# Reordered software pipelines: the expert loop's transpose stage, and the attention loop's score, weigh, look-ahead and deferred block-finish work

A Trainium2 kernel in raw Bass, reviewed for correctness before it was run.

## The reference

~~~python
import numpy as np
import jax
import jax.numpy as jnp
def _softmax(x, axis=-1):
    return jax.nn.softmax(x, axis=axis)
def _gelu(x):
    return jax.nn.gelu(x, approximate=True)
def _silu(x):
    return jax.nn.silu(x)
def _sigmoid(x):
    return jax.nn.sigmoid(x)
def _layernorm(x, axis=-1, eps=1e-05):
    m = jnp.mean(x, axis=axis, keepdims=True)
    v = jnp.var(x, axis=axis, keepdims=True)
    return (x - m) / jnp.sqrt(v + eps)
def _scatter_add(tgt, idx, src, axis=0):
    return tgt.at[idx].add(src)
def _segment_sum(src, seg, n):
    return jax.ops.segment_sum(src, seg, n)
kernel_name = 'mk_macaron_d1_jaxref_r4_f051a0'
def setup_inputs(seed: int=0):
    np.random.seed(seed)
    _w = jnp.asarray
    def _L0_attn_setup():
        import jax, jax.numpy as jnp
        import numpy as np
        B, T, D = (2, 512, 512)
        QH, KVH = (16, 4)
        HD = D // QH
        def rotate_half(x):
            d = x.shape[-1] // 2
            return jnp.concatenate([-x[..., d:], x[..., :d]], axis=-1)
        def rope_tables(head_dim, seq_len, theta=10000.0):
            freqs = 1.0 / theta ** (jnp.arange(0, head_dim, 2, dtype=jnp.float32) / head_dim)
            t = jnp.arange(seq_len, dtype=jnp.float32)
            ang = t[:, None] * freqs[None, :]
            cos = jnp.tile(jnp.cos(ang), (1, 2))
            sin = jnp.tile(jnp.sin(ang), (1, 2))
            return (cos, sin)
        def apply_rope(x, cos, sin):
            c = cos[None, None, :, :]
            s = sin[None, None, :, :]
            return x * c + rotate_half(x) * s
        key = jax.random.key(seed)
        kx, kq, kk, kv, ko = jax.random.split(key, 5)
        scale = D ** (-0.5)
        return {'x': jax.random.normal(kx, (B, T, D), dtype=jnp.float32), 'wq': jax.random.normal(kq, (D, D), dtype=jnp.float32) * scale, 'wk': jax.random.normal(kk, (D, KVH * HD), dtype=jnp.float32) * scale, 'wv': jax.random.normal(kv, (D, KVH * HD), dtype=jnp.float32) * scale, 'wo': jax.random.normal(ko, (D, D), dtype=jnp.float32) * scale}
    _L0_attn_in = _L0_attn_setup()
    def _L0_ffn_setup():
        import jax, jax.numpy as jnp
        import numpy as np
        N_EXPERTS = 8
        TOP_K = 2
        D_MODEL = 512
        D_FF = 256
        BATCH, SEQ = (2, 512)
        def _trunc_normal(key, shape, fan_in):
            std = jnp.sqrt(1.0 / 3.0) / jnp.sqrt(float(fan_in))
            return jax.random.truncated_normal(key, -2.0, 2.0, shape, dtype=jnp.float32) * std
        key = jax.random.key(seed)
        kx, kr, k1, k2, k3 = jax.random.split(key, 5)
        x = jax.random.normal(kx, (BATCH, SEQ, D_MODEL), dtype=jnp.float32)
        router_w = jax.random.uniform(kr, (N_EXPERTS, D_MODEL), dtype=jnp.float32, minval=-1.0, maxval=1.0) / jnp.sqrt(float(D_MODEL))
        w1 = _trunc_normal(k1, (N_EXPERTS, D_MODEL, D_FF), D_MODEL)
        w2 = _trunc_normal(k2, (N_EXPERTS, D_MODEL, D_FF), D_MODEL)
        w3 = _trunc_normal(k3, (N_EXPERTS, D_FF, D_MODEL), D_FF)
        return {'x': x, 'router_w': router_w, 'w1': w1, 'w2': w2, 'w3': w3}
    _L0_ffn_in = _L0_ffn_setup()
    _d = {'L0_attn_x': _L0_attn_in['x'], 'L0_attn_wq': _L0_attn_in['wq'], 'L0_attn_wk': _L0_attn_in['wk'], 'L0_attn_wv': _L0_attn_in['wv'], 'L0_attn_wo': _L0_attn_in['wo'], 'L0_ffn_router_w': _L0_ffn_in['router_w'], 'L0_ffn_w1': _L0_ffn_in['w1'], 'L0_ffn_w2': _L0_ffn_in['w2'], 'L0_ffn_w3': _L0_ffn_in['w3']}
    _x0 = _d['L0_attn_x']
    _d['L0_attn_x'] = jax.random.normal(jax.random.fold_in(jax.random.key(seed), 1), (1, 2048, 512), dtype=_x0.dtype)
    del _x0
    return _d
def reference(L0_attn_x, L0_attn_wq, L0_attn_wk, L0_attn_wv, L0_attn_wo, L0_ffn_router_w, L0_ffn_w1, L0_ffn_w2, L0_ffn_w3):
    def _L0_attn_ref(x, wq, wk, wv, wo):
        import jax, jax.numpy as jnp
        import numpy as np
        B, T, D = (2, 512, 512)
        QH, KVH = (16, 4)
        HD = D // QH
        def rotate_half(x):
            d = x.shape[-1] // 2
            return jnp.concatenate([-x[..., d:], x[..., :d]], axis=-1)
        def rope_tables(head_dim, seq_len, theta=10000.0):
            freqs = 1.0 / theta ** (jnp.arange(0, head_dim, 2, dtype=jnp.float32) / head_dim)
            t = jnp.arange(seq_len, dtype=jnp.float32)
            ang = t[:, None] * freqs[None, :]
            cos = jnp.tile(jnp.cos(ang), (1, 2))
            sin = jnp.tile(jnp.sin(ang), (1, 2))
            return (cos, sin)
        def apply_rope(x, cos, sin):
            c = cos[None, None, :, :]
            s = sin[None, None, :, :]
            return x * c + rotate_half(x) * s
        b, t, d = x.shape
        cos, sin = rope_tables(HD, t)
        q = (x @ wq).reshape(b, t, QH, HD).transpose(0, 2, 1, 3)
        k = (x @ wk).reshape(b, t, KVH, HD).transpose(0, 2, 1, 3)
        v = (x @ wv).reshape(b, t, KVH, HD).transpose(0, 2, 1, 3)
        q = apply_rope(q, cos, sin)
        k = apply_rope(k, cos, sin)
        g = QH // KVH
        k = jnp.repeat(k, g, axis=1)
        v = jnp.repeat(v, g, axis=1)
        attn = jnp.einsum('bhqd,bhkd->bhqk', q, k) / np.sqrt(HD)
        mask = jnp.triu(jnp.ones((t, t), dtype=bool), k=1)
        attn = jnp.where(mask[None, None], -jnp.inf, attn)
        attn = jax.nn.softmax(attn, axis=-1)
        out = jnp.einsum('bhqk,bhkd->bhqd', attn, v)
        out = out.transpose(0, 2, 1, 3).reshape(b, t, d)
        return out @ wo
    def _L0_ffn_ref(x, router_w, w1, w2, w3):
        import jax, jax.numpy as jnp
        import numpy as np
        N_EXPERTS = 8
        TOP_K = 2
        D_MODEL = 512
        D_FF = 256
        BATCH, SEQ = (2, 512)
        def _trunc_normal(key, shape, fan_in):
            std = jnp.sqrt(1.0 / 3.0) / jnp.sqrt(float(fan_in))
            return jax.random.truncated_normal(key, -2.0, 2.0, shape, dtype=jnp.float32) * std
        B, S, D = x.shape
        xf = x.reshape(-1, D)
        n_tokens = xf.shape[0]
        logits = xf @ router_w.T
        topk_vals, topk_idx = jax.lax.top_k(logits, TOP_K)
        topk_weights = jax.nn.softmax(topk_vals, axis=-1)
        gate = jax.nn.silu(jnp.einsum('nd,edf->enf', xf, w1))
        value = jnp.einsum('nd,edf->enf', xf, w2)
        expert_out = jnp.einsum('enf,efd->end', gate * value, w3)
        tok = jnp.arange(n_tokens)[:, None]
        selected = expert_out[topk_idx, tok]
        out = jnp.sum(selected * topk_weights[..., None], axis=1)
        return out.reshape(B, S, D)
    x = L0_attn_x
    x = x + 0.5 * _L0_ffn_ref(_layernorm(x, axis=-1), L0_ffn_router_w, L0_ffn_w1, L0_ffn_w2, L0_ffn_w3)
    x = x + _L0_attn_ref(_layernorm(x, axis=-1), L0_attn_wq, L0_attn_wk, L0_attn_wv, L0_attn_wo)
    x = x + 0.5 * _L0_ffn_ref(_layernorm(x, axis=-1), L0_ffn_router_w, L0_ffn_w1, L0_ffn_w2, L0_ffn_w3)
    return x
_drawn_inputs = setup_inputs
def setup_inputs(seed=0):
    import zlib
    import numpy as np
    out = dict(_drawn_inputs(seed))
    spreads = {}
    factors = {}
    for name, (base, spread) in spreads.items():
        noise = np.random.default_rng([zlib.crc32(name.encode()), seed]).standard_normal(out[name].shape)
        drawn = base * np.exp(spread * noise) if base else spread * noise
        out[name] = jnp.asarray(drawn.astype(out[name].dtype))
    for name, factor in factors.items():
        out[name] = (out[name] * factor).astype(out[name].dtype)
    return out
~~~

## The kernel before

This version passed the check below.

~~~python
from contextlib import ExitStack
import concourse.bass as bass
from concourse import mybir
P = 128
T = 2048
D = 512
NT = T // P
NE = 8
FF = 256
NJ = 39
NS = NJ * P
RW = 516
QH = 16
HD = 32
KVH = 4
NB = 4
BQ = 512
F32 = mybir.dt.float32
F32R = mybir.dt.float32r
BF16 = mybir.dt.bfloat16
I32 = mybir.dt.int32
U32 = mybir.dt.uint32
ALU = mybir.AluOpType
ACT = mybir.ActivationFunctionType
AX = mybir.AxisListType
C_ID = 0
C_PAD = 128
C_IOTA = 130
C_TRI8 = C_IOTA + P
C_THR = C_TRI8 + 64
C_IOTAJ = C_THR + 16
C_TOK = C_IOTAJ + NJ * NE
CW = C_TOK + 2 * NT
CB_U = 0
CB_ONE = 128
CB_MASK = 256
CBW = 768
KB1 = 1024
BASE = 16640
Q0 = BASE
Q1 = Q0 + 32 * KB1
Q3 = Q0 + 96 * KB1
A_K = Q0 + 128 * KB1
A_V = A_K + 32 * KB1
A_T = A_V + 8 * KB1
KEEP = 225600
NG = 5
class Queue:
    def __init__(self, nc, ctx, eng, name):
        self.e = eng
        self.s = ctx.enter_context(nc.semaphore(f"s_{name}"))
        self.n = 0
        self.seen = {}
    def need(self, *marks):
        for m in marks:
            if m is not None and self.seen.get(m[0].name, 0) < m[1]:
                self.e.wait_ge(m[0], m[1])
                self.seen[m[0].name] = m[1]
    def mark(self, ins):
        self.n += 1
        ins.then_inc(self.s, 1)
        return (self.s, self.n)
class Landing:
    def __init__(self, nc, ctx, name):
        self.s = ctx.enter_context(nc.semaphore(f"d_{name}"))
        self.n = 0
    def mark(self, ins):
        self.n += 16
        ins.then_inc(self.s, 16)
        return (self.s, self.n)
class Prog:
    pass
def setup(nc, ctx):
    g = Prog()
    g.nc = nc
    g.ctx = ctx
    g.pe = Queue(nc, ctx, nc.tensor, "pe")
    g.act = Queue(nc, ctx, nc.scalar, "act")
    g.dve = Queue(nc, ctx, nc.vector, "dve")
    g.pool = Queue(nc, ctx, nc.gpsimd, "pool")
    g.sp = Queue(nc, ctx, nc.sync, "sp")
    g.bank = [ctx.enter_context(nc.psum_tensor(f"bank{i}", [P, 2, 512], F32)) for i in range(4)]
    g.land = {}
    return g
def land(g, name):
    if name not in g.land:
        g.land[name] = Landing(g.nc, g.ctx, name)
    return g.land[name]
def bk(g, i):
    return g.bank[i // 2][:, i % 2, :]
class Area:
    def __init__(self, g, at, end):
        self.g, self.at, self.end = g, at, end
    def __call__(self, name, shape, dt=F32):
        n = 2 if dt == BF16 else 4
        for d in shape[1:]:
            n *= d
        t = self.g.nc.alloc_sbuf_tensor_at(name, shape, dt, offset=self.at)
        self.at += -(-n // 32) * 32
        assert self.at <= self.end, (name, self.at, self.end)
        return t
class Banks:
    def __init__(self, ids):
        self.ids, self.free, self.n = ids, [None] * len(ids), 0
    def take(self):
        self.n = (self.n + 1) % len(self.ids)
        return self.n, self.ids[self.n], self.free[self.n]
def rstd_of(g, var_eps, sd, y, t, ready):
    dve, act, nc = g.dve, g.act, g.nc
    act.need(ready)
    m = act.mark(nc.scalar.activation(sd, var_eps, ACT.Sqrt))
    dve.need(m)
    m = dve.mark(nc.vector.reciprocal(y, sd))
    dve.need(m)
    m = dve.mark(nc.vector.tensor_tensor(t, y, y, ALU.mult))
    dve.need(m)
    m = dve.mark(nc.vector.tensor_tensor(t, t, var_eps, ALU.mult))
    dve.need(m)
    m = dve.mark(nc.vector.tensor_scalar(t, t, -0.5, 1.5, ALU.mult, ALU.add))
    dve.need(m)
    return dve.mark(nc.vector.tensor_tensor(y, y, t, ALU.mult))
class Router:
    def __init__(self, g, f, area, small, xnd, RT):
        self.g, self.f, self.xnd, self.RT = g, f, xnd, RT
        self.XN = area(f"XN{f}", [P, 4, D])
        self.xT = area(f"xT{f}", [P, 2, D])
        self.st = small(f"st{f}", [P, 4, 6])
        self.mv = small(f"mv{f}", [P, 4, 2])
        self.sm = small(f"sm{f}", [P, 4, 4])
        self.LG = small(f"LG{f}", [P, NT, NE])
        self.M8 = small(f"M8{f}", [P, NT, 8])
        self.I8 = small(f"I8{f}", [P, NT, 8], U32)
        self.m_xn = None
        self.m_store = None
        self.m_tr = [None] * NT
        self.m_xT = [None] * NT
        self.m_lg = [None] * NT
        self.m_lc = [None] * NT
        self.m_ix = [None] * NT
    def norm(self, q, x4, ready):
        g, nc, dve = self.g, self.g.nc, self.g.dve
        st, mv, sm = self.st, self.mv, self.sm
        dve.need(*ready)
        for c in range(4):
            m = dve.mark(nc.vector.bn_stats(st[:, c, :], x4[:, c, :]))
        dve.need(m)
        for c in range(4):
            m = dve.mark(nc.vector.bn_aggr(mv[:, c, :], st[:, c, :]))
        dve.need(m)
        m = dve.mark(nc.vector.tensor_scalar(sm[:, 0, :], mv[:, :, 1], 1e-5, None, ALU.add))
        m = rstd_of(g, sm[:, 0, :], sm[:, 1, :], sm[:, 2, :], sm[:, 3, :], m)
        dve.need(m, self.m_store, self.m_tr[4 * q - 1] if q else None)
        for c in range(4):
            self.m_xn = dve.mark(nc.vector.tensor_scalar(self.XN[:, c, :], x4[:, c, :], mv[:, c, 0:1],
                                                         sm[:, 2, c:c + 1], ALU.subtract, ALU.mult))
        g.sp.need(self.m_xn)
        self.m_store = land(g, f"xn{self.f}").mark(nc.sync.dma_start(
            self.xnd[512 * q:512 * q + 512, :].rearrange("(i p) d -> p i d", p=P), self.XN[:]))
    def turn(self, i, banks):
        g, nc, pe, act = self.g, self.g.nc, self.g.pe, self.g.act
        n, w, free = banks.take()
        pe.need(self.m_xn, free, g.m_const)
        for k in range(4):
            ins = nc.tensor.transpose(bk(g, w)[:, k * P:k * P + P], self.XN[:, i % 4, k * P:k * P + P],
                                      g.K[:, C_ID:C_ID + P])
        self.m_tr[i] = pe.mark(ins)
        act.need(self.m_tr[i], self.m_lg[i - 2] if i >= 2 else None)
        self.m_xT[i] = banks.free[n] = act.mark(nc.scalar.copy(self.xT[:, i % 2, :], bk(g, w)))
    def logits(self, i, banks):
        g, nc, pe, dve = self.g, self.g.nc, self.g.pe, self.g.dve
        n, w, free = banks.take()
        pe.need(self.m_xT[i], free, g.m_rt)
        for k in range(4):
            ins = nc.tensor.matmul(bk(g, w)[:, 0:NE], self.xT[:, i % 2, k * P:k * P + P],
                                   self.RT[:, k * NE:k * NE + NE], start=(k == 0), stop=(k == 3))
        self.m_lg[i] = pe.mark(ins)
        dve.need(self.m_lg[i])
        self.m_lc[i] = banks.free[n] = dve.mark(nc.vector.tensor_copy(self.LG[:, i, :], bk(g, w)[:, 0:NE]))
    def best(self, q):
        g, nc, dve = self.g, self.g.nc, self.g.dve
        dve.need(self.m_lc[4 * q + 3])
        for i in range(4 * q, 4 * q + 4):
            m = dve.mark(nc.vector.max(self.M8[:, i, :], self.LG[:, i, :]))
        dve.need(m)
        for i in range(4 * q, 4 * q + 4):
            self.m_ix[i] = dve.mark(nc.vector.max_index(self.I8[:, i, :], self.M8[:, i, :], self.LG[:, i, :]))
def route(g, f, R, after):
    nc, pe, act, dve, sp = g.nc, g.pe, g.act, g.dve, g.sp
    big = Area(g, A_K, A_T)
    LL = big(f"LL{f}", [P, 2 * NT, P])
    HV = big(f"HV{f}", [P, 2 * NT, 3, NJ])
    K = big(f"KF{f}", [P, CW])
    small = g.small
    IF = small(f"IF{f}", [P, 2, NT])
    OH = small(f"OH{f}", [P, 2, NT, NE])
    A = small(f"A{f}", [P, NT, NE], BF16)
    cm = small(f"cm{f}", [P, NE, 16])
    tl = small(f"tl{f}", [P, NE])
    c8 = small(f"c8{f}", [P, NE, NE])
    ba = small(f"ba{f}", [P, NE])
    en = small(f"en{f}", [P, NE])
    SL = small(f"SL{f}", [P, NT, NE])
    SF = small(f"SF{f}", [P, 2 * NT])
    SI = small(f"SI{f}", [P, 2 * NT], I32)
    HI = small(f"HI{f}", [P, 2, 2 * NT], I32)
    HF = small(f"HF{f}", [P, 2, 2 * NT])
    cj = small(f"cj{f}", [P, NJ, NE])
    EF = small(f"EF{f}", [P, NJ])
    EI = small(f"EI{f}", [P, NJ], I32)
    wd = small(f"wd{f}", [P, 4, NT])
    WV = small(f"WV{f}", [P, 2, NT])
    TF = small(f"TF{f}", [P, NJ])
    TD = small(f"TD{f}", [P, NJ])
    TK = small(f"TK{f}", [P, NJ], U32)
    DI = small(f"DI{f}", [P, NJ], U32)
    DW = small(f"DW{f}", [P, NJ])
    M8, I8 = R.M8, R.I8
    sp.need(*after)
    m_k = land(g, f"k{f}").mark(nc.sync.dma_start(K[:], g.consts))
    dve.need(R.m_ix[NT - 1], *after)
    m_d = dve.mark(nc.vector.tensor_tensor(wd[:, 0, :], M8[:, :, 1], M8[:, :, 0], ALU.subtract))
    act.need(m_d)
    m_e = act.mark(nc.scalar.activation(wd[:, 1, :], wd[:, 0, :], ACT.Exp))
    m = dve.mark(nc.vector.tensor_copy(IF[:], I8[:, :, 0:2].rearrange("p i k -> p k i")))
    dve.need(m, m_k)
    m = dve.mark(nc.vector.tensor_tensor(
        OH[:], K[:, C_IOTA:C_IOTA + NE].unsqueeze(1).unsqueeze(1).to_broadcast([P, 2, NT, NE]),
        IF[:].unsqueeze(3).to_broadcast([P, 2, NT, NE]), ALU.is_equal))
    dve.need(m)
    m_A = dve.mark(nc.vector.tensor_tensor(A[:], OH[:, 0, :, :], OH[:, 1, :, :], ALU.add))
    pe.need(m_A, *after)
    one = g.KB[:, CB_ONE:CB_ONE + P]
    for i in range(NT):
        ins = nc.tensor.matmul(bk(g, 1)[:, 0:NE], one, A[:, i, :], start=(i == 0), stop=(i == NT - 1))
    m_n = pe.mark(ins)
    nc.tensor.matmul(bk(g, 0)[:, 0:P], g.KB[:, CB_U:CB_U + P], A[:].rearrange("p i e -> p (i e)"),
                     start=True, stop=False)
    for i in range(NT - 1):
        n = NT - 1 - i
        ins = nc.tensor.matmul(bk(g, 0)[:, (i + 1) * NE:P].rearrange("p (i e) -> p i e", e=NE), one,
                               A[:, i:i + 1, :].to_broadcast([P, n, NE]), start=False, stop=(i == NT - 2))
    m_rk = pe.mark(ins)
    dve.need(m_n)
    m = dve.mark(nc.vector.tensor_tensor(
        cm[:], bk(g, 1)[:, 0:NE].unsqueeze(2).to_broadcast([P, NE, 16]),
        K[:, C_THR:C_THR + 16].unsqueeze(1).to_broadcast([P, NE, 16]), ALU.is_gt))
    dve.need(m)
    m = dve.mark(nc.vector.tensor_reduce(tl[:], cm[:], AX.X, ALU.add))
    dve.need(m)
    m = dve.mark(nc.vector.tensor_tensor(
        c8[:], K[:, C_TRI8:C_TRI8 + 64].rearrange("p (a b) -> p a b", b=NE),
        tl[:].unsqueeze(1).to_broadcast([P, NE, NE]), ALU.mult))
    dve.need(m)
    m_ba = dve.mark(nc.vector.tensor_reduce(ba[:], c8[:], AX.X, ALU.add))
    dve.need(m_ba, m_rk)
    m = dve.mark(nc.vector.scalar_tensor_tensor(
        out=SL[:], in0=ba[:].unsqueeze(1).to_broadcast([P, NT, NE]), scalar=128.0,
        in1=bk(g, 0)[:, 0:P].rearrange("p (i e) -> p i e", e=NE), op0=ALU.mult, op1=ALU.add))
    dve.need(m)
    for k in range(2):
        m = dve.mark(nc.vector.tensor_tensor(OH[:, k], SL[:], OH[:, k], ALU.mult))
    dve.need(m)
    m = dve.mark(nc.vector.tensor_reduce(SF[:].rearrange("p (k i) -> p k i", k=2), OH[:], AX.X, ALU.add))
    dve.need(m)
    m = dve.mark(nc.vector.tensor_copy(SI[:], SF[:]))
    dve.need(m)
    nc.vector.tensor_scalar(HI[:, 0, :], SI[:], 7, None, ALU.logical_shift_right)
    m = dve.mark(nc.vector.tensor_scalar(HI[:, 1, :], SI[:], 127, None, ALU.bitwise_and))
    dve.need(m)
    m_hf = dve.mark(nc.vector.tensor_copy(HF[:], HI[:]))
    dve.need(m_e)
    m = dve.mark(nc.vector.tensor_scalar(wd[:, 2, :], wd[:, 1, :], 1.0, None, ALU.add))
    dve.need(m)
    m = dve.mark(nc.vector.reciprocal(wd[:, 3, :], wd[:, 2, :]))
    dve.need(m)
    m = dve.mark(nc.vector.tensor_tensor(wd[:, 0, :], wd[:, 1, :], wd[:, 3, :], ALU.mult))
    nc.vector.tensor_scalar(WV[:, 0, :], wd[:, 3, :], 0.5, None, ALU.mult)
    dve.need(m)
    m_w = dve.mark(nc.vector.tensor_scalar(WV[:, 1, :], wd[:, 0, :], 0.5, None, ALU.mult))
    dve.need(m_hf, m_w)
    iot = K[:, C_IOTA:C_IOTA + P]
    m = dve.mark(nc.vector.tensor_tensor(
        HV[:, :, 2, :], iot[:, 0:NJ].unsqueeze(1).to_broadcast([P, 2 * NT, NJ]),
        HF[:, 0, :].unsqueeze(2).to_broadcast([P, 2 * NT, NJ]), ALU.is_equal))
    dve.need(m)
    nc.vector.tensor_tensor(HV[:, :, 0, :], HV[:, :, 2, :],
                            K[:, C_TOK:C_TOK + 2 * NT].unsqueeze(2).to_broadcast([P, 2 * NT, NJ]), ALU.mult)
    m_hv = dve.mark(nc.vector.tensor_tensor(
        HV[:, :, 1, :], HV[:, :, 2, :],
        WV[:].rearrange("p k i -> p (k i)").unsqueeze(2).to_broadcast([P, 2 * NT, NJ]), ALU.mult))
    for q in range(4):
        m_ll = dve.mark(nc.vector.tensor_tensor(
            LL[:, 8 * q:8 * q + 8, :], iot.unsqueeze(1).to_broadcast([P, 8, P]),
            HF[:, 1, 8 * q:8 * q + 8].unsqueeze(2).to_broadcast([P, 8, P]), ALU.is_equal))
        pe.need(m_hv, m_ll)
        for n in range(8 * q, 8 * q + 8):
            ins = nc.tensor.matmul(bk(g, 2)[:, 0:3 * NJ], LL[:, n, :], HV[:, n, :, :].rearrange("p v j -> p (v j)"),
                                   start=(n == 0), stop=(n == 2 * NT - 1))
    m_sl = pe.mark(ins)
    m_en = dve.mark(nc.vector.tensor_tensor(en[:], ba[:], tl[:], ALU.add))
    dve.need(m_en)
    m = dve.mark(nc.vector.tensor_tensor(
        cj[:], K[:, C_IOTAJ:C_IOTAJ + NJ * NE].rearrange("p (j e) -> p j e", e=NE),
        en[:].unsqueeze(1).to_broadcast([P, NJ, NE]), ALU.is_ge))
    dve.need(m)
    m = dve.mark(nc.vector.tensor_reduce(EF[:], cj[:], AX.X, ALU.add))
    dve.need(m)
    m = dve.mark(nc.vector.tensor_scalar(EF[:], EF[:], float(NE - 1), None, ALU.min))
    dve.need(m)
    m_EI = dve.mark(nc.vector.tensor_copy(EI[:], EF[:]))
    dve.need(m_sl)
    ps = bk(g, 2)
    nc.vector.tensor_copy(TF[:], ps[:, 0:NJ])
    nc.vector.tensor_copy(DW[:], ps[:, NJ:2 * NJ])
    m = dve.mark(nc.vector.tensor_scalar(TD[:], ps[:, 2 * NJ:3 * NJ], K[:, C_PAD + 1:C_PAD + 2], K[:, C_PAD:C_PAD + 1],
                                         ALU.mult, ALU.add))
    dve.need(m)
    m_TK = dve.mark(nc.vector.tensor_copy(TK[:], TF[:]))
    m_DI = dve.mark(nc.vector.tensor_tensor(DI[:], TD[:], TF[:], ALU.add))
    return TK, DI, DW, EI, m_TK, m_DI, m_EI
def experts(g, f, acc, acc_ready, xnd, W12, W3, w_ready, routed, m_store):
    nc, pe, act, dve, pool = g.nc, g.pe, g.act, g.dve, g.pool
    TK, DI, DW, EI, m_TK, m_DI, m_EI = routed
    ident = g.K[:, C_ID:C_ID + P]
    t = Area(g, A_T, A_T + 30 * KB1)
    XG = t(f"XG{f}", [P, NG, D])
    XGT = t(f"XGT{f}", [P, 2, D])
    G1 = t(f"G1{f}", [P, 2, FF])
    GG = t(f"GG{f}", [P, 2, FF])
    GT = t(f"GT{f}", [P, 2, FF])
    Y = t(f"Y{f}", [P, 3, D])
    m_xg = [None] * NJ
    m_T = [None] * NJ
    m_xgt = [None] * NJ
    m_H = [None] * NJ
    m_gg = [None] * NJ
    m_gt = [None] * NJ
    m_G = [None] * NJ
    m_Yp = [None] * NJ
    m_Y = [None] * NJ
    m_add = [None] * NJ
    ev = [None] * NJ
    at = lambda ms, j: ms[j] if 0 <= j < len(ms) else None
    def gather(j):
        pool.need(m_TK, m_DI, m_store, at(m_T, j - NG))
        m_xg[j] = land(g, f"xg{j % NG}").mark(nc.gpsimd.indirect_dma_start(
            out=XG[:, j % NG, :], out_offset=None, in_=xnd[:, :],
            in_offset=bass.IndirectOffsetOnAxis(ap=TK[:, j:j + 1], axis=0)))
    def transp(j):
        pe.need(m_xg[j], at(m_xgt, j - 1), m_DI)
        for k in range(4):
            ins = nc.tensor.transpose(bk(g, 0)[:, k * P:k * P + P], XG[:, j % NG, k * P:k * P + P], ident)
        m_T[j] = pe.mark(ins)
        act.need(m_T[j], at(m_H, j - 2))
        m_xgt[j] = act.mark(nc.scalar.copy(XGT[:, j % 2, :], bk(g, 0)))
    def up(j):
        pe.need(m_EI, w_ready)
        ev[j] = nc.tensor.value_load(EI[0:1, j:j + 1], min_val=0, max_val=NE - 1)
        pe.need(m_xgt[j], at(m_gg, j - 2))
        for k in range(4):
            ins = nc.tensor.matmul(bk(g, 2 + j % 2), XGT[:, j % 2, k * P:k * P + P],
                                   W12[:, bass.ds(ev[j] * 2048 + k * 512, 512)], start=(k == 0), stop=(k == 3))
        m_H[j] = pe.mark(ins)
        act.need(m_H[j], at(m_gg, j - 2))
        m = act.mark(nc.scalar.activation(G1[:, j % 2, :], bk(g, 2 + j % 2)[:, 0:FF], ACT.Silu))
        dve.need(m, at(m_G, j - 2))
        m_gg[j] = dve.mark(nc.vector.tensor_tensor(GG[:, j % 2, :], G1[:, j % 2, :],
                                                   bk(g, 2 + j % 2)[:, FF:2 * FF], ALU.mult))
    def gtr(j):
        pe.need(m_gg[j], at(m_gt, j - 1))
        for k in range(2):
            ins = nc.tensor.transpose(bk(g, 1)[:, k * P:k * P + P], GG[:, j % 2, k * P:k * P + P], ident)
        m_G[j] = pe.mark(ins)
        dve.need(m_G[j], at(m_Yp, j - 2))
        m_gt[j] = dve.mark(nc.vector.tensor_copy(GT[:, j % 2, :], bk(g, 1)[:, 0:FF]))
    def down(j):
        pe.need(m_gt[j], at(m_Y, j - 2))
        for k in range(2):
            ins = nc.tensor.matmul(bk(g, 4 + j % 2), GT[:, j % 2, k * P:k * P + P],
                                   W3[:, bass.ds(ev[j] * 1024 + k * 512, 512)], start=(k == 0), stop=(k == 1))
        m_Yp[j] = pe.mark(ins)
        dve.need(m_Yp[j], at(m_add, j - 3))
        m_Y[j] = dve.mark(nc.vector.tensor_scalar(Y[:, j % 3, :], bk(g, 4 + j % 2), DW[:, j:j + 1], None, ALU.mult))
        pool.need(m_Y[j], at(m_add, j - 1), *acc_ready)
        m_add[j] = land(g, f"add{f}").mark(nc.gpsimd.indirect_dma_start(
            out=acc[:, :], out_offset=bass.IndirectOffsetOnAxis(ap=DI[:, j:j + 1], axis=0),
            in_=Y[:, j % 3, :], in_offset=None, compute_op=ALU.add))
    for j in range(NG - 1):
        gather(j)
    transp(0)
    for j in range(NJ + 1):
        if j < NJ:
            up(j)
        if j >= 1:
            gtr(j - 1)
        if j + 1 < NJ:
            transp(j + 1)
        if j + NG - 1 < NJ:
            gather(j + NG - 1)
        if j >= 1:
            down(j - 1)
    return m_add[NJ - 1]
def project(g, x1, x1_done, wq, wk, wv, rope, state):
    nc, pe, act, dve, sp = g.nc, g.pe, g.act, g.dve, g.sp
    ident = g.K[:, C_ID:C_ID + P]
    Qs, Ks, V = state
    t = Area(g, A_T, KEEP)
    WQ = t("WQ", [P, 4, 768])
    X = t("XA", [P, 3, D])
    cs = t("cs", [P, 3, 64])
    xT = t("xTA", [P, 2, D])
    t1 = t("t1", [P, 640])
    t2 = t("t2", [P, 640])
    N = t("NA", [P, 20, 96], F32R)
    st = t("stA", [P, 6])
    mv = t("mvA", [P, 3, 2])
    sm = t("smA", [P, 4])
    Nf = N[:].bitcast(F32)
    for q in (sp, dve, act, pe):
        q.need(*x1_done)
    m_w = None
    for ap, o, n in ((wq, 0, 512), (wk, 512, 128), (wv, 640, 128)):
        m_w = land(g, "wqkv").mark(nc.sync.dma_start(WQ[:, :, o:o + n], ap.rearrange("(k p) n -> p k n", p=P)))
    m_x = [None] * NT
    m_cs = [None] * NT
    m_xT = [None] * NT
    m_tr = [None] * NT
    m_P = [None] * NT
    m_rope = [None] * NT
    m_v = [None] * NT
    m_N = [None] * NT
    m_T = [None] * NT
    m_ev = {}
    m_xn = [None] * NT
    at = lambda ms, j: ms[j] if 0 <= j < len(ms) else None
    hd = lambda ap: ap.rearrange("p (h d) -> p h d", d=HD)
    m_one = dve.mark(nc.vector.memset(Ks[96:98, :, :].bitcast(F32), 1.0))
    def load(i):
        b = i % 3
        sp.need(at(m_tr, i - 3), at(m_rope, i - 3))
        m_x[i] = land(g, f"xa{b}").mark(nc.sync.dma_start(X[:, b, :], x1[i * P:i * P + P, :]))
        m_cs[i] = land(g, f"cs{b}").mark(nc.sync.dma_start(cs[:, b, :], rope[i * P:i * P + P, :]))
    def norm(i):
        b = i % 3
        dve.need(m_x[i])
        m = dve.mark(nc.vector.bn_stats(st[:], X[:, b, :]))
        dve.need(m)
        m = dve.mark(nc.vector.bn_aggr(mv[:, b, :], st[:]))
        dve.need(m)
        m = dve.mark(nc.vector.tensor_scalar(sm[:, 0:1], mv[:, b, 1:2], 1e-5, None, ALU.add))
        m = rstd_of(g, sm[:, 0:1], sm[:, 1:2], sm[:, 2:3], sm[:, 3:4], m)
        dve.need(m)
        m_xn[i] = dve.mark(nc.vector.tensor_scalar(X[:, b, :], X[:, b, :], mv[:, b, 0:1], sm[:, 2:3],
                                                   ALU.subtract, ALU.mult))
    def transp(i):
        pe.need(m_xn[i], at(m_xT, i - 1))
        for k in range(4):
            ins = nc.tensor.transpose(bk(g, 4)[:, k * P:k * P + P], X[:, i % 3, k * P:k * P + P], ident)
        m_tr[i] = pe.mark(ins)
        act.need(m_tr[i], at(m_P, i - 2))
        m_xT[i] = act.mark(nc.scalar.copy(xT[:, i % 2, :], bk(g, 4)))
    def qkv(i):
        pe.need(m_w, m_xT[i], at(m_rope, i - 2), at(m_v, i - 2))
        for o, n in ((0, 512), (512, 256)):
            for k in range(4):
                ins = nc.tensor.matmul(g.bank[i % 2][:, o // 512, 0:n], xT[:, i % 2, k * P:k * P + P],
                                       WQ[:, k, o:o + n], start=(k == 0), stop=(k == 3))
        m_P[i] = pe.mark(ins)
    def rope_split(i):
        b = i % 3
        flat = g.bank[i % 2][:].rearrange("p a n -> p (a n)")
        qk = hd(flat[:, 0:640])
        turn = lambda lo: cs[:, b, lo:lo + 16].unsqueeze(1).to_broadcast([P, 20, 16])
        dve.need(m_P[i], m_cs[i], at(m_N, i - 1))
        nc.vector.tensor_tensor(hd(t1[:]), qk, cs[:, b, 0:32].unsqueeze(1).to_broadcast([P, 20, HD]), ALU.mult)
        nc.vector.tensor_tensor(hd(t2[:])[:, :, 0:16], qk[:, :, 16:32], turn(32), ALU.mult)
        m_rope[i] = dve.mark(nc.vector.tensor_tensor(hd(t2[:])[:, :, 16:32], qk[:, :, 0:16], turn(48), ALU.mult))
        act.need(m_rope[i])
        m_v[i] = act.mark(nc.scalar.copy(V[:, i, :], flat[:, 640:768]))
        dve.need(m_rope[i])
        m_r = dve.mark(nc.vector.tensor_tensor(t1[:], t1[:], t2[:], ALU.add))
        r = hd(t1[:])
        act.need(m_r, at(m_T, i - 1))
        nc.scalar.copy(N[:, 0:16, 0:64].rearrange("p h (a d) -> p h a d", a=2),
                       r[:, 0:16, :].unsqueeze(2).to_broadcast([P, 16, 2, HD]))
        m_hi = act.mark(nc.scalar.copy(N[:, 16:20, :].rearrange("p h (a d) -> p h a d", d=HD)[:, :, 0:3:2, :],
                                       r[:, 16:20, :].unsqueeze(2).to_broadcast([P, 4, 2, HD])))
        if i + 2 < NT:
            norm(i + 2)
        dve.need(m_r, m_hi, at(m_T, i - 1))
        nc.vector.tensor_tensor(N[:, 0:16, 64:96], r[:, 0:16, :], Nf[:, 0:16, 0:32], ALU.subtract)
        m_N[i] = dve.mark(nc.vector.tensor_tensor(N[:, 16:20, 32:64], r[:, 16:20, :], Nf[:, 16:20, 0:32],
                                                  ALU.subtract))
    ring = Banks([5, 6, 7])
    def stack(i):
        pe.need(m_N[i])
        for q in range(5):
            n, w, free = ring.take()
            pe.need(free)
            for h in range(4):
                ins = nc.tensor.transpose(bk(g, w)[0:96, h * P:h * P + P], Nf[:, 4 * q + h, :], ident)
            m_T[i] = pe.mark(ins)
            src = bk(g, w)[0:96, :].rearrange("p (h n) -> p h n", h=4)
            if q < 4:
                dst = Qs[i // 4][0:96, 4 * q:4 * q + 4, (i % 4) * P:(i % 4) * P + P]
            else:
                dst = Ks[0:96, :, i * P:i * P + P]
            if q != 2:
                act.need(m_T[i])
                ring.free[n] = m_ev[(i, q)] = act.mark(nc.scalar.copy(dst, src))
            else:
                dve.need(m_T[i])
                ring.free[n] = m_ev[(i, q)] = dve.mark(nc.vector.tensor_copy(dst, src))
    load(0)
    load(1)
    load(2)
    norm(0)
    norm(1)
    transp(0)
    for i in range(NT + 1):
        if i < NT:
            qkv(i)
        if i >= 1:
            stack(i - 1)
        if i + 1 < NT:
            transp(i + 1)
        if i < NT:
            rope_split(i)
        if i + 3 < NT:
            load(i + 3)
    return [m_one, m_v[NT - 1]] + [m_ev[(NT - 1, q)] for q in range(5)]
def attend(g, state, ready, x1, wo, out, make_router):
    nc, pe, act, dve, pool, sp = g.nc, g.pe, g.act, g.dve, g.pool, g.sp
    ident = g.K[:, C_ID:C_ID + P]
    mask = g.KB[:, CB_MASK:CB_MASK + 512]
    Qs, Ks, V = state
    t = Area(g, A_T, KEEP)
    WO = t("WO", [P, 4, D])
    PP = [t(f"PP{i}", [P, 2, BQ]) for i in range(3)]
    OT = t("OT", [P, 4, BQ])
    RC = t("RC", [P, BQ])
    mT = t("mT", [32, BQ], F32R)
    ones = t("ones", [P, HD])
    PM = t("PM", [P, 64, 4])
    M2 = t("M2", [P, 4, QH, 2], F32R)
    NM = t("NM", [P, 64])
    M2f = M2[:].bitcast(F32)
    low = Area(g, Q0, Q1)
    XO = low("XO", [P, 4, D])
    R = make_router(low)
    scale = float(HD) ** -0.5
    for q in (sp, dve, act, pe, pool):
        q.need(*ready)
    m_wo = land(g, "wo").mark(nc.sync.dma_start(WO[:], wo.rearrange("(k p) n -> p k n", p=P)))
    m_ones = dve.mark(nc.vector.memset(ones[:], 1.0))
    spare = Banks([6, 7])
    m_m = [None] * NB
    m_mt = [None]
    def top(b, h, c, k):
        i, w, free = spare.take()
        n = BQ if k < b else (c + 1) * P
        pe.need(free)
        m = pe.mark(nc.tensor.matmul(bk(g, w)[:, 0:n], Qs[b][0:96, h, c * P:c * P + P],
                                     Ks[0:96, h // 4, k * BQ:k * BQ + n], start=True, stop=True))
        dve.need(m, m_mt[0])
        dst = PM[:, h * 4 + c, k:k + 1]
        if k < b:
            spare.free[i] = dve.mark(nc.vector.tensor_reduce(dst, bk(g, w)[:, 0:n], AX.X, ALU.max))
        else:
            spare.free[i] = dve.mark(nc.vector.tensor_tensor_reduce(
                out=bk(g, w)[:, 0:n], in0=bk(g, w)[:, 0:n], in1=mask[:, BQ - n:BQ], scale=1.0,
                scalar=-3.0e38, op0=ALU.add, op1=ALU.max, accum_out=dst))
    def turn(b):
        dve.need(*spare.free)
        m = dve.mark(nc.vector.tensor_reduce(NM[:], PM[:, :, 0:b + 1], AX.X, ALU.max, negate=True))
        dve.need(m, m_mt[0])
        nm = NM[:].rearrange("p (h c) -> p c h", c=4)
        m = dve.mark(nc.vector.tensor_copy(M2[:, :, :, 0], nm))
        dve.need(m)
        m = dve.mark(nc.vector.tensor_tensor(M2[:, :, :, 1], nm, M2f[:, :, :, 0], ALU.subtract))
        i, w, free = spare.take()
        pe.need(m, free)
        for c in range(4):
            ins = nc.tensor.transpose(bk(g, w)[0:32, c * P:c * P + P],
                                      M2f[:, c, :, :].rearrange("p h a -> p (h a)"), ident)
        m_mt[0] = pe.mark(ins)
        dve.need(m_mt[0], m_m[b - 1] if b else None)
        spare.free[i] = dve.mark(nc.vector.tensor_copy(mT[:], bk(g, w)[0:32, :]))
        sp.need(spare.free[i])
        for h in range(QH):
            m_m[b] = land(g, f"m{b}").mark(nc.sync.dma_start(
                Qs[b][96:98, h, :].bitcast(F32), mT[2 * h:2 * h + 2, :].bitcast(F32)))
    units = [(b, p, k) for b in range(NB) for p in range(8) for k in range(4 * b + 4)]
    uid = {u: n for n, u in enumerate(units)}
    m_S = {}
    m_E = {}
    m_P = {}
    m_free = {}
    m_norm = {}
    m_proj = [None] * NB
    m_add = [None] * NB
    m_x2 = [None] * NB
    def first(b, k):
        return max(0, k - 4 * b) * P
    def score(u):
        b, p, k = u
        n = uid[u]
        o = first(b, k)
        ps = g.bank[n % 2]
        pe.need(m_m[b], m_E.get(n - 2))
        for h in range(2):
            ins = nc.tensor.matmul(ps[:, h, o:BQ], Ks[0:98, p // 2, k * P:k * P + P],
                                   Qs[b][0:98, 2 * p + h, o:BQ], start=True, stop=True)
        m_S[n] = pe.mark(ins)
        act.need(m_S[n], m_P.get(n - 3))
        m_E[n] = act.mark(nc.scalar.activation(PP[n % 3][:, :, o:BQ], ps[:, :, o:BQ], ACT.Exp, scale=scale))
        if k >= 4 * b:
            pool.need(m_E[n])
            m_mask[n] = pool.mark(nc.gpsimd.affine_select(
                out=PP[n % 3][:, :, o:o + P], in_=PP[n % 3][:, :, o:o + P], pattern=[[0, 2], [1, P]],
                compare_op=ALU.is_ge, fill=0.0, base=0, channel_multiplier=-1))
    m_mask = {}
    def weigh(u):
        b, p, k = u
        n = uid[u]
        o = first(b, k)
        last = k == 4 * b + 3
        w = 4 + p % 2
        pe.need(m_E[n], m_mask.get(n), m_ones, m_free.get((b, p - 2) if p >= 2 else (b - 1, p + 6)))
        vo = 64 * (p % 2)
        ro = 64 - vo
        for lhs, at in ((V[:, k, (p // 2) * HD:(p // 2) * HD + HD], vo), (ones[:], ro)):
            for h in range(2):
                ins = nc.tensor.matmul(bk(g, w)[at + 32 * h:at + 32 * h + 32, o:BQ], lhs, PP[n % 3][:, h, o:BQ],
                                       start=(k == 0), stop=last)
        m_P[n] = pe.mark(ins)
        if last:
            q = p // 2
            act.need(m_P[n], m_proj[b - 1] if b else None, m_norm.get((b, q - 1) if q else (b - 1, 3)))
            nc.scalar.copy(RC[vo:vo + 64, :], bk(g, w)[ro:ro + 64, :])
            m_free[(b, p)] = act.mark(nc.scalar.copy(OT[vo:vo + 64, q, :], bk(g, w)[vo:vo + 64, :]))
            if p % 2:
                dve.need(m_free[(b, p)])
                m = dve.mark(nc.vector.reciprocal(RC[:], RC[:]))
                dve.need(m)
                m_norm[(b, q)] = dve.mark(nc.vector.tensor_tensor(OT[:, q, :], OT[:, q, :], RC[:], ALU.mult))
    def residual(b):
        sp.need(m_S[uid[(0, 7, 3)]], R.m_xn, m_x2[b - 1] if b else None)
        return land(g, "xo").mark(nc.sync.dma_start(
            XO[:], x1[BQ * b:BQ * b + BQ, :].rearrange("(i p) d -> p i d", p=P)))
    def proj(b, c, m_xo):
        i, w, free = spare.take()
        pe.need(free, m_wo, m_norm[(b, 3)])
        for k in range(4):
            ins = nc.tensor.matmul(bk(g, w), OT[:, k, c * P:c * P + P], WO[:, k, :], start=(k == 0), stop=(k == 3))
        m_proj[b] = pe.mark(ins)
        dve.need(m_proj[b], m_xo)
        m_add[b] = spare.free[i] = dve.mark(nc.vector.tensor_tensor(XO[:, c, :], bk(g, w), XO[:, c, :], ALU.add))
    def store(b):
        sp.need(m_add[b])
        m_x2[b] = land(g, "x2").mark(nc.sync.dma_start(
            out[BQ * b:BQ * b + BQ, :].rearrange("(i p) d -> p i d", p=P), XO[:]))
        R.norm(b, XO, [m_add[b]])
    def finish(b):
        m_xo = residual(b)
        todo = [lambda c=c: proj(b, c, m_xo) for c in range(4)] + [lambda: store(b)]
        for c in range(4):
            todo.append(lambda c=c: R.turn(4 * b + c, spare))
            todo.append(lambda c=c: R.logits(4 * b + c, spare))
        return todo + [lambda: R.best(b)]
    tops = lambda b: [(b, h, c, k) for h in range(QH) for c in range(4) for k in range(b + 1)]
    for x in tops(0):
        top(*x)
    turn(0)
    n = 0
    extra = []
    for b in range(NB):
        mine = [u for u in units if u[0] == b]
        ahead = tops(b + 1) if b + 1 < NB else []
        done = 0
        for j, u in enumerate(mine):
            score(u)
            want = min(len(ahead), -(-len(ahead) * (j + 1) // (len(mine) - 5)))
            if done < want:
                top(*ahead[done])
                done += 1
            if extra:
                extra.pop(0)()
            if n >= 1:
                weigh(units[n - 1])
            while done < want:
                top(*ahead[done])
                done += 1
            if j == 2 and b:
                extra += finish(b - 1)
            if ahead and j == len(mine) - 5:
                turn(b + 1)
            n += 1
    weigh(units[-1])
    for x in extra + finish(NB - 1):
        x()
    return R, m_x2, m_S[uid[(2, 7, 11)]], m_S[uid[units[-1]]]
def load_up(g, eng, f, W12, w1, w2):
    for e in range(NE):
        for h, w in enumerate((w1, w2)):
            m = land(g, f"w{f}").mark(eng.dma_start(
                W12[:, e * 2048:e * 2048 + 2048].rearrange("p (k h f) -> p k h f", k=4, h=2)[:, :, h, :],
                w[e].rearrange("(k p) f -> p k f", p=P)))
    return m
def load_down(g, eng, f, W3, w3):
    for e in range(NE):
        m = land(g, f"w{f}").mark(eng.dma_start(
            W3[:, e * 1024:e * 1024 + 1024].rearrange("p (k n) -> p k n", k=2),
            w3[e].rearrange("(k p) n -> p k n", p=P)))
    return m
def build(nc, a, out, parts="fAF"):
    ctx = ExitStack()
    with ctx:
        g = setup(nc, ctx)
        pe, sp, act, dve, pool = g.pe, g.sp, g.act, g.dve, g.pool
        x = a["L0_attn_x"].rearrange("b t d -> (b t) d")
        xnd = [nc.dram_tensor(f"xn_{f}", [T, D], F32, kind="Internal").ap() for f in range(2)]
        x1 = nc.dram_tensor("x1", [T + P, D], F32, kind="Internal").ap()
        x1 = out if parts == "f" else x1
        ctx.enter_context(nc.sbuf_tensor("fence", [P, (229344 - BASE) // 4 - 8], F32))
        keep = Area(g, KEEP, 229344)
        g.consts = a["consts"]
        g.K = keep("K", [P, C_PAD + 2])
        g.KB = keep("KB", [P, CBW], BF16)
        RT = keep("RT", [P, 4 * NE])
        W = lambda f: (nc.alloc_sbuf_tensor_at(f"W12_{f}", [P, NE * 2048], F32, offset=Q1),
                       nc.alloc_sbuf_tensor_at(f"W3_{f}", [P, NE * 1024], F32, offset=Q3))
        xa = Area(g, A_K, A_T)
        X = xa("X0", [P, NT, D])
        Z = xa("Z", [P, D])
        m_x = []
        for q in range(4):
            m_x.append(land(g, f"x{q}").mark(nc.sync.dma_start(
                X[:, 4 * q:4 * q + 4, :], x[512 * q:512 * q + 512, :].rearrange("(i p) d -> p i d", p=P))))
            if q == 0:
                land(g, "k").mark(nc.sync.dma_start(g.K[:], a["consts"][:, 0:C_PAD + 2]))
                g.m_const = land(g, "k").mark(nc.sync.dma_start(g.KB[:], a["consts_b"]))
                g.m_rt = land(g, "rt").mark(nc.sync.dma_start(
                    RT[:].rearrange("p (k e) -> p k e", e=NE), a["router_t"].rearrange("(k p) e -> p k e", p=P)))
        W12, W3 = W(0)
        pool.need(m_x[3])
        load_up(g, nc.gpsimd, 0, W12, a["L0_ffn_w1"], a["L0_ffn_w2"])
        m_w = load_down(g, nc.gpsimd, 0, W3, a["L0_ffn_w3"])
        m_z = dve.mark(nc.vector.memset(Z[:], 0.0))
        low = Area(g, Q0, Q1)
        R = Router(g, 0, low, low, xnd[0], RT)
        banks = Banks(list(range(8)))
        for q in range(4):
            R.norm(q, X[:, 4 * q:4 * q + 4, :], [m_x[q]])
            sp.need(m_x[q])
            m_acc = [land(g, "acc").mark(nc.sync.dma_start(
                x1[512 * q:512 * q + 512, :].rearrange("(i p) d -> p i d", p=P), X[:, 4 * q:4 * q + 4, :]))]
            R.turn(4 * q, banks)
            for i in range(4 * q, 4 * q + 4):
                if i % 4 < 3:
                    R.turn(i + 1, banks)
                R.logits(i, banks)
            R.best(q)
        sp.need(m_z)
        m_acc.append(land(g, "dump").mark(nc.sync.dma_start(x1[T:T + P, :], Z[:])))
        if parts != "f":
            m_acc[1] = land(g, "dump").mark(nc.sync.dma_start(out[T:T + P, :], Z[:]))
        g.small = Area(g, A_T + 26 * KB1, KEEP)
        routed = route(g, 0, R, [R.m_xn, *m_acc, *banks.free])
        m_f1 = experts(g, 0, x1, m_acc, xnd[0], W12, W3, m_w, routed, R.m_store)
        if parts == "f":
            sp.need(m_f1)
            return
        Qs = [nc.alloc_sbuf_tensor_at(f"Qs{b}", [P, QH, BQ], F32R, offset=Q0 + 32 * KB1 * b) for b in range(NB)]
        Ks = nc.alloc_sbuf_tensor_at("Ks", [P, KVH, T], F32R, offset=A_K)
        V = nc.alloc_sbuf_tensor_at("V", [P, NT, P], F32, offset=A_V)
        ready = project(g, x1, [m_f1], a["L0_attn_wq"], a["L0_attn_wk"], a["L0_attn_wv"], a["rope"], (Qs, Ks, V))
        R, m_x2, m_up, m_down = attend(g, (Qs, Ks, V), ready, x1, a["L0_attn_wo"], out,
                                       lambda area: Router(g, 1, area, area, xnd[1], RT))
        W12, W3 = W(1)
        sp.need(m_up)
        load_up(g, nc.sync, 1, W12, a["L0_ffn_w1"], a["L0_ffn_w2"])
        sp.need(m_down)
        m_w = load_down(g, nc.sync, 1, W3, a["L0_ffn_w3"])
        g.small = Area(g, A_T + 26 * KB1, KEEP)
        after = [R.m_xn, m_x2[-1], R.m_ix[NT - 1], R.m_lg[NT - 1], R.m_store]
        routed = route(g, 1, R, after)
        m_f2 = experts(g, 1, out, m_x2, xnd[1], W12, W3, m_w, routed, R.m_store)
        sp.need(m_f2)
def consts():
    import numpy as np
    k = np.zeros((P, CW), np.float32)
    k[:, C_ID:C_ID + P] = np.eye(P)
    k[:, C_PAD] = T + np.arange(P)
    k[:, C_PAD + 1] = -k[:, C_PAD]
    k[:, C_IOTA:C_IOTA + P] = np.arange(P)
    k[:, C_TRI8:C_TRI8 + 64] = (np.arange(NE)[None, :] < np.arange(NE)[:, None]).reshape(1, 64)
    k[:, C_THR:C_THR + 16] = 128 * np.arange(16)
    k[:, C_IOTAJ:C_IOTAJ + NJ * NE] = np.repeat(np.arange(NJ), NE)
    k[:, C_TOK:C_TOK + 2 * NT] = np.arange(P)[:, None] + P * (np.arange(2 * NT) % NT)[None, :]
    return k
def consts_b():
    import numpy as np
    from concourse import mybir as mb
    kb = np.zeros((P, CBW), np.float32)
    kb[:, CB_U:CB_U + P] = np.triu(np.ones((P, P)), 1)
    kb[:, CB_ONE:CB_ONE + P] = 1.0
    kb[:, CB_MASK + 384:CB_MASK + 512] = np.triu(np.full((P, P), -1e30), 1)
    return kb.astype(mb.dt.np(mb.dt.bfloat16))
def rope_table():
    import numpy as np
    fr = np.float32(1.0) / np.float32(10000.0) ** (np.arange(0, HD, 2, dtype=np.float32) / np.float32(HD))
    ang = np.arange(T, dtype=np.float32)[:, None] * fr[None, :].astype(np.float32)
    c, s = np.cos(ang), np.sin(ang)
    return np.concatenate([c, c, -s, s], axis=1).astype(np.float32)
def kernel(**inputs):
    import numpy as np
    import concourse.bacc as bacc
    from concourse import mybir as mb
    from concourse.bass_utils import run_bass_kernel_spmd
    arrays = {k: np.ascontiguousarray(v) for k, v in inputs.items() if k != "L0_ffn_router_w"}
    arrays["router_t"] = np.ascontiguousarray(np.asarray(inputs["L0_ffn_router_w"]).T)
    arrays["consts"] = consts()
    arrays["consts_b"] = consts_b()
    arrays["rope"] = rope_table()
    nc = bacc.Bacc("TRN2", target_bir_lowering=False, num_devices=1)
    aps = {n: nc.dram_tensor(n, v.shape, mb.dt.from_np(v.dtype), kind="ExternalInput").ap() for n, v in arrays.items()}
    out = nc.dram_tensor("out", [T + P, D], mb.dt.float32, kind="ExternalOutput").ap()
    build(nc, aps, out)
    r = run_bass_kernel_spmd(nc, [arrays], core_ids=[0])
    return r.results[0]["out"][:T].reshape(1, T, D)
~~~

## The change

The change aims to keep TensorE from waiting on ScalarE and VectorE. In the expert loop, the transposes of the previous tile's gated activations are issued ahead of the next tile's up-projection. In attention, the value/denominator matmuls now trail the scores by two units instead of one, so each exponential has a full unit more to finish. The row-max look-ahead for the next block is spread over two fill points per unit, and the previous block's output projection, residual and routing work is interleaved at every second unit.

~~~diff
--- before.py
+++ after.py
@@ -388,12 +388,12 @@
     for j in range(NG - 1):
         gather(j)
     transp(0)
     for j in range(NJ + 1):
+        if j >= 1:
+            gtr(j - 1)
         if j < NJ:
             up(j)
-        if j >= 1:
-            gtr(j - 1)
         if j + 1 < NJ:
             transp(j + 1)
         if j + NG - 1 < NJ:
             gather(j + NG - 1)
@@ -553,8 +553,9 @@
         q.need(*ready)
     m_wo = land(g, "wo").mark(nc.sync.dma_start(WO[:], wo.rearrange("(k p) n -> p k n", p=P)))
     m_ones = dve.mark(nc.vector.memset(ones[:], 1.0))
     spare = Banks([6, 7])
+    tops = lambda b: [(b, h, c, k) for h in range(QH) for c in range(4) for k in range(b + 1)]
     m_m = [None] * NB
     m_mt = [None]
     def top(b, h, c, k):
         i, w, free = spare.take()
@@ -628,12 +629,14 @@
         w = 4 + p % 2
         pe.need(m_E[n], m_mask.get(n), m_ones, m_free.get((b, p - 2) if p >= 2 else (b - 1, p + 6)))
         vo = 64 * (p % 2)
         ro = 64 - vo
-        for lhs, at in ((V[:, k, (p // 2) * HD:(p // 2) * HD + HD], vo), (ones[:], ro)):
-            for h in range(2):
-                ins = nc.tensor.matmul(bk(g, w)[at + 32 * h:at + 32 * h + 32, o:BQ], lhs, PP[n % 3][:, h, o:BQ],
-                                       start=(k == 0), stop=last)
+        for h in range(2):
+            nc.tensor.matmul(bk(g, w)[vo + 32 * h:vo + 32 * h + 32, o:BQ], V[:, k, (p // 2) * HD:(p // 2) * HD + HD],
+                             PP[n % 3][:, h, o:BQ], start=(k == 0), stop=last)
+        for h in range(2):
+            ins = nc.tensor.matmul(bk(g, w)[ro + 32 * h:ro + 32 * h + 32, o:BQ], ones[:],
+                                   PP[n % 3][:, h, o:BQ], start=(k == 0), stop=last)
         m_P[n] = pe.mark(ins)
         if last:
             q = p // 2
             act.need(m_P[n], m_proj[b - 1] if b else None, m_norm.get((b, q - 1) if q else (b - 1, 3)))
@@ -667,36 +670,38 @@
         for c in range(4):
             todo.append(lambda c=c: R.turn(4 * b + c, spare))
             todo.append(lambda c=c: R.logits(4 * b + c, spare))
         return todo + [lambda: R.best(b)]
-    tops = lambda b: [(b, h, c, k) for h in range(QH) for c in range(4) for k in range(b + 1)]
     for x in tops(0):
         top(*x)
     turn(0)
     n = 0
     extra = []
     for b in range(NB):
         mine = [u for u in units if u[0] == b]
         ahead = tops(b + 1) if b + 1 < NB else []
+        stops = 2 * (len(mine) - 6)
         done = 0
-        for j, u in enumerate(mine):
-            score(u)
-            want = min(len(ahead), -(-len(ahead) * (j + 1) // (len(mine) - 5)))
-            if done < want:
-                top(*ahead[done])
-                done += 1
-            if extra:
-                extra.pop(0)()
-            if n >= 1:
-                weigh(units[n - 1])
+        def fill(stop):
+            nonlocal done
+            want = min(len(ahead), -(-len(ahead) * stop // stops))
             while done < want:
                 top(*ahead[done])
                 done += 1
-            if j == 2 and b:
+        for j, u in enumerate(mine):
+            score(u)
+            fill(2 * j + 1)
+            if extra and j % 2:
+                extra.pop(0)()
+            if n >= 2:
+                weigh(units[n - 2])
+            fill(2 * j + 2)
+            if j == 3 and b:
                 extra += finish(b - 1)
             if ahead and j == len(mine) - 5:
                 turn(b + 1)
             n += 1
+    weigh(units[-2])
     weigh(units[-1])
     for x in extra + finish(NB - 1):
         x()
     return R, m_x2, m_S[uid[(2, 7, 11)]], m_S[uid[units[-1]]]
~~~

## The check

The check is the build for the chip, then a run in the instruction-level simulator with its race detector on. The run must end, and the outputs must be finite and agree with the reference within bounds. The ways it can end:

A. it passes
B. a data race: two accesses to the same memory (SBUF, PSUM or DRAM) that nothing orders, a PSUM bank conflict among them
C. a semaphore race: a wait that different increments can meet, or an increment or clear that is not ordered with a wait and can change what the wait sees
D. deadlock or hang: instructions wait on each other for ever, whether the build finds the cycle, the simulator stops, or the run times out
E. NaN or inf turns up in an output or on the way
F. wrong values: finite, but they differ from the reference by more than the check allows
G. a read of memory that was never written or still holds another tile's data, or an access out of bounds
H. the build refuses the kernel: no space, an operand or instruction that the hardware rules do not allow, or a check of the builder such as low-precision accumulation
I. the chip stops the program with an error

## The review, before the run

All waits go through `need(...)` on marks created earlier in program order, so a wait cycle is not possible. The real danger is a mark that is missing, or older than intended, when `need` reads it. Each moved call was checked for that.

**Expert loop: safe.**
- `gtr(j-1)` needs `m_gg[j-1]` and `m_gt[j-2]`, both set in earlier trips.
- `up(j)` overwrites `GG[:, j % 2]` after `m_G[j-2]`, set one trip earlier.
- GT waits on `m_Yp[j-2]`, XGT on `m_H[j-2]`, and banks 2/3 on `m_gg[j-2]`. All are present when read.
- At j = NJ only `gtr` and `down` run, as before.

**PP and the score banks: safe.**
- `score(n)` waits on `m_E.get(n - 2)` for its bank pair.
- The exponential into `PP[n % 3]` waits on `m_P.get(n - 3)`. With a lag of two, `weigh(n-3)` was issued in the previous trip, so three buffers are just enough.
- `weigh(units[-2])` and `weigh(units[-1])` drain the tail before the last `finish`.

**weigh's split loops: safe.** The matmuls, order, flags and destinations are unchanged, and the mark is still on the last matmul.

**Look-ahead: safe.** `stops = 2 * (len(mine) - 6)` is reached by `fill(2 * j + 2)` at j = len−7. `turn(b + 1)` comes at j = len−5, so PM is complete. The `nonlocal done` refers to a local of `attend`, which is legal.

**Extra queue length: safe.** It holds 14 items, popped on odd j from 5, so it is empty by j = 31. The shortest block that uses it has 64 units.

**OT, the attention output buffer: not safe.** ScalarE writes it in `weigh` when `last`, and TensorE reads it in `proj`. The only guard against overwriting the previous block is `act.need(m_P[n], m_proj[b - 1] if b else None, ...)`. `m_proj[b]` is reassigned by each of the four `proj(b, c)` calls, so the guard is complete only if c = 3 has already been issued.

Counting trips for block 1:
- `finish(0)` is appended at the end of j = 3.
- Pops happen under `if extra and j % 2`: proj(0,0) at j = 5, proj(0,1) at 7, proj(0,2) at 9, proj(0,3) at 11.
- Block 1 has 8 values of k per p, so p = 0 is `last` at unit 7. With lag two it is weighed at j = 9, after that trip's pop.

At j = 9, `m_proj[0]` is therefore the mark of proj(0,2). ScalarE then copies block 1's heads 0–1 into `OT[0:64, 0, :]`, all 512 columns. proj(0,3) is issued at j = 11 and still has to read block 0's `OT[:, 0, 384:512]`.

Nothing orders that read against the write. proj(0,3) needs `free, m_wo, m_norm[(b, 3)]`, all of them older or from VectorE. TensorE's latest ScalarE wait before it is `m_E` of unit 9, from `score(11)`. That exponential precedes the OT copy in ScalarE's queue. VectorE does not wait on `m_free` until p = 1 ends, so no indirect chain exists either. The Trainium skill's page "Trainium Architecture — The Big Picture" says engines run in parallel and synchronise only through semaphores, so these two accesses are unordered.

The old schedule issued proj(0,3) at j = 6 and weighed unit 7 at j = 8, so the guard saw the final mark. Block 2 (pop at 11, write at 13) and block 3 (write at 17) remain safe; block 1 alone breaks.

If the copy lands first, rows 384–511 also get another block's unnormalised values for two heads. That would be a wrong result, but the race detector should report the unordered ScalarE write and TensorE read of OT.

**Least trust:** the `m_proj[b - 1]` guard together with the odd-j popping.

Chances: A 3%, B 87%, C 1%, D 1%, E 1%, F 5%, G 1%, H 1%, I 0%.

Forecast: B

## The result

The version failed with a data race.

~~~text
RaceCondition: Single-core race (core 0)
READ(OT_5289) without proper synchronization with prior op WRITE(OT_5289) which is Activation instruction #303, but this READ is only synchronized with Activation instructions through #301.
Prior Instruction I-6837 : ACT TensorCopy out=[dt.float32@OT_5289_set:[[2048, 64], [1, 512]]] in=[dt.float32@bank2_set:[[1024, 64], [1, 512]]]  update:S[s_act]++1
Current Instruction I-6881 :  PE Matmult wait:S[s_dve]>=730 out=[dt.float32@bank3_set+512:[[1024, 128], [1, 512]]] in=[dt.float32@WO_5285_set:[[2048, 128], [1, 512]], dt.float32@OT_5289_set+384:[[2048, 128], [1, 128]]] start_tensor_calc=True stop_tensor_calc=False tile_size=(128, 128) tile_position=(0, 0) 
~~~

## The repair

A later version passed the same check. Against the failing version:

~~~diff
--- before.py
+++ after.py
@@ -690,7 +690,7 @@
         for j, u in enumerate(mine):
             score(u)
             fill(2 * j + 1)
-            if extra and j % 2:
+            if extra and (j < 8 or j % 2):
                 extra.pop(0)()
             if n >= 2:
                 weigh(units[n - 2])
~~~

## Why

The fault is a guard that collects its mark too early. In `weigh`, ScalarE may overwrite OT after this wait:

`act.need(m_P[n], m_proj[b - 1] if b else None, ...)`

`m_proj[b]` is not one mark. Each of the four `proj(b, c)` calls replaces it through `m_proj[b] = pe.mark(ins)`. The guard therefore covers only the calls already issued when that `weigh` is traced.

**The order in block 1.**
- `if j == 3 and b: extra += finish(b - 1)` sits after the pop, so the first pop is in a later trip.
- `if extra and j % 2:` pops at j = 5, 7, 9 and 11: proj(0,0), proj(0,1), proj(0,2), proj(0,3).
- Block 1 has eight units per p. The last unit of p = 0 is unit 7, and `weigh(units[n - 2])` handles it at j = 9, after that trip's pop.
- At that point `m_proj[0]` is the mark of proj(0,2). ScalarE copies into `OT[0:64, 0, :]`.
- proj(0,3) comes two trips later and reads `OT[:, k, 384:512]`, still expecting block 0.

**The message agrees.** The write takes 64 partitions and 512 columns from `bank2_set` with no offset. That is PSUM bank 4 from partition 0, so p is even, and the OT address without offset makes it p = 0. The read is `OT_5289_set+384` with start true, so c = 3 and k = 0.

**The numbers also agree.** Counting the ScalarE compute calls in code order:
- the first router issues 4 square roots and 16 copies, 20 in all;
- the first routing issues 1 exponential;
- the experts issue 39 × 2 = 78;
- the projection issues 16 × 9 = 144;
- block 0 of attention issues 32 exponentials and 16 copies, 48 in all.

That is 291. The exponentials of block 1's units 0 to 9 bring it to 301. The RC copy is 302 and the OT copy is 303. At j = 11, `score` waits on `m_E.get(n - 2)`, the exponential of unit 9. TensorE is thus synchronised through 301, two short of the write.

**Before the change** the pops ran at j = 3, 4, 5 and 6, and unit 7 was weighed at j = 8. `m_proj[0]` already held its final mark.

**The repair** is one condition: `if extra and (j < 8 or j % 2):`. The four `proj` calls now pop at j = 4, 5, 6 and 7, before the weigh at j = 9. The guard then takes proj(0,3)'s mark, and ScalarE waits for every read of block 0's OT. This is a cure, because it places a real semaphore wait between the reads and the write. Blocks 2 and 3 first write OT at j = 13 and j = 17. They were already safe with the slower pops.

The guard itself stays fragile: its correctness still depends on where the pops fall.

The swap of `gtr` and `up`, the split loops in `weigh`, the move of `tops` and the `fill` function play no part in the race. The lag of two in fact moves the write one trip later. The repaired version keeps all of them and passes.

The message calls the write the prior operation, but the evidence does not settle which access would come first on a chip, or what values would have resulted. The run stopped at the detector.

## On a chip

Yes, it can do harm. By the code, nothing makes the matmul precede the copy, and ScalarE may start the copy once unit 7's weigh matmuls, which TensorE issues before proj(0,3), have finished; if it lands first, output rows 384–511 get block 1's unnormalised values for heads 0 and 1. The Trainium skill's page "Trainium Architecture — The Big Picture" calls unsynchronised concurrent access to the same memory a real hazard; the actual timing on a chip is not run.

## The review in hindsight

The review named the fault and chose the right letter. The deciding step was to treat `m_proj[b]` as a slot that four calls overwrite, and to ask which value it holds when the guard reads it: "At j = 9, `m_proj[0]` is therefore the mark of proj(0,2)."

That took two schedules laid side by side: the odd-trip pops at 5, 7, 9 and 11, and the weigh of unit 7 at j = 9 after that trip's pop. The review then looked for an indirect order and found that TensorE's last ScalarE wait was the exponential of unit 9, which precedes the OT copy in ScalarE's queue. The tool's "only synchronized with Activation instructions through #301" against write #303 is that same gap.

It also checked the old schedule and blocks 2 and 3 with numbers, which narrowed the failure to block 1. The tool reported the very pair it named, c = 3 against p = 0. No real flaw shows.

## What to carry to other kernels

When a guard waits on a mark that several calls overwrite, it protects only against the calls issued before the guard is traced. After any change to when deferred work is issued, recount the trip of the last reader's issue against the trip of the next writer, for the shortest block first. A later overwrite does not help if the last reader is delayed past it. Program order between engines gives no protection: here TensorE knew ScalarE only up to two instructions before the write.
